# A change to a kernel

A Trainium2 kernel in raw Bass. Each change is traced through the code before it is run; then its result is given, and at the end why.

## The inputs

The reference program's inputs, by name, type and shape:

~~~text
x: float32 [6250, 256]
src: int32 [100000]
dst: int32 [100000]
L0_gnn_W_self: float32 [256, 256]
L0_gnn_W_neigh: float32 [256, 256]
L0_gnn_b: float32 [256]
L0_ffn_gamma: float32 [256]
L0_ffn_beta: float32 [256]
L0_ffn_Wr: float32 [256, 8]
L0_ffn_br: float32 [8]
L0_ffn_W1: float32 [8, 256, 512]
L0_ffn_b1: float32 [8, 512]
L0_ffn_W2: float32 [8, 512, 256]
L0_ffn_b2: float32 [8, 256]
~~~

## The kernel

This version passes the check below. Parts that the changes do not touch are left out, as marked.

~~~python
import math
from contextlib import ExitStack
import concourse.bass as bass
from concourse import mybir
P = 128
F32 = mybir.dt.float32
I32 = mybir.dt.int32
U32 = mybir.dt.uint32
ALU = mybir.AluOpType
ACT = mybir.ActivationFunctionType
AX = mybir.AxisListType
EPS = 1e-5
GT = 4
GS = 4
LC = 7
CHUNKS = (3, *[LC] * 6, 4)
AHEAD = 5
XF = 3
XP = 6
XR = 9
XW = 3
XY = 6
CONSTS = 16
EMPTY = 18
SHARE = 17 * P
RAW = 6
DENSE_BLOCKS = (0, 3, 6, 9, 18, 27, 47)
DENSE_GAP = (1.25, 2.3)
MERGE_CLAIMS = ((28, 12), (32, 16), (36, 20), (40, 24), (44, 28))
LAST_CLAIM = 40
MERGES_BESIDE = (3, 3, 3, 2, 2, 2, 2, 2)
TILES_BEHIND = 2
MERGE_BUFFERS = 15
MERGE_SEMS = 4
STAGE_BUFFERS = 3
FIRST_LIST = 8
LIST_STEP = 4
FINISH_GAP = (3.45, 3.18)
TILE_GAP = 1.75
BLOCK_STEPS = {"turn": (0, 0), "copy": (1, 0), "product": (2, 1), "x1": (3, 1), "root": (3, 1), "normal": (4, 2),
               "store": (4, 2), "second": (5, 2), "turn_normal": (5, 3), "copy_normal": (6, 3), "router": (7, 4),
               "choose": (8, 4), "shares": (8, 4), "place": (9, 5), "slots": (10, 5), "count": (11, 6), "list": (12, 6),
               "scatter": (13, 7)}
TILE_STEPS = {"turn": (0, 0), "copy": (1, 0), "hidden": (2, 1), "bias": (3, 1), "gelu": (3, 1), "result": (4, 2),
              "weigh": (5, 2), "store": (7, 4), "add": (9, 5)}
DENSE_STEPS = {"hidden": (0, 0), "bias": (1, 0), "gelu": (1, 0), "result": (2, 1), "sum": (3, 1)}
def plan(NB, NG, NE):
    done_at = []
    for n in range(NB - 1):
        g = int((NG * GT * P * math.sqrt((NB - 1 - n) / NB) - 1024) // (GT * P))
        done_at.append(NG - 1 - max(g, 0))
    done_at.append(NG - 1)
    late = NB - 5
    block_at = {step: [] for step in BLOCK_STEPS}
    for n in range(NB):
        if n == NB - 1:
            first = NG + 1
        else:
            first = max(done_at[n] + 2, AHEAD + math.ceil(FINISH_GAP[0] * min(n, FIRST_LIST + LIST_STEP) + FINISH_GAP[1] * max(n - FIRST_LIST - LIST_STEP, 0)), block_at["turn"][-1] + 3 if n else 0)
        if n >= late:
            first = max(first, *(block_at[step][-1] - at[1] for step, at in BLOCK_STEPS.items()))
            if n == late:
                first = max(first, block_at["choose"][-1] + 1 - BLOCK_STEPS["product"][1])
        for step, at in BLOCK_STEPS.items():
            block_at[step].append(first + at[n >= late])
    placed = [n + 1 - sum(d <= n for d in DENSE_BLOCKS) for n in range(NB)]
    lists = []
    for n in [*range(FIRST_LIST, NB - 8, LIST_STEP), NB - 7, NB - 5]:
        lists.append((n, 2 * placed[n] - (NE - 1)))
    lists.append((NB - 3, 2 * placed[NB - 3] + NE * (P - 1) // P))
    runs, tight, list_of = [], [], []
    at = 0.0
    for d, n in enumerate(DENSE_BLOCKS):
        for e in range(NE):
            at = max(at + DENSE_GAP[FIRST_LIST + LIST_STEP <= n < late], block_at["copy_normal"][n] + 1)
            runs.append((at, False, NE * d + e))
    at = 0.0
    for c, (n, upto) in enumerate(lists):
        ready = max(block_at["scatter"][n], block_at["list"][n]) + 2
        for j in range(len(tight), upto):
            tight.append(c >= len(lists) - 5)
            if tight[-1]:
                gap = 1.0 if len(tight) > 1 and tight[-2] else TILE_STEPS["bias"][0] + 1 - TILE_STEPS["hidden"][1]
            at = max(at + (gap if tight[-1] else TILE_GAP), ready)
            list_of.append(c)
            runs.append((at + TILE_STEPS["hidden"][tight[-1]], True, j))
    for i in range(TILES_BEHIND):
        runs[i - TILES_BEHIND] = (NG + i, True, len(tight) - TILES_BEHIND + i)
    order = []
    dense_at = {step: [] for step in DENSE_STEPS}
    tile_at = {step: [] for step in TILE_STEPS}
    slot = 0
    for at, is_tile, i in sorted(runs):
        slot = max(slot + 1, math.ceil(at))
        order.append((is_tile, i))
        if is_tile:
            for step, off in TILE_STEPS.items():
                tile_at[step].append(slot - TILE_STEPS["hidden"][tight[i]] + off[tight[i]])
        else:
            for step, off in DENSE_STEPS.items():
                dense_at[step].append(slot + off[DENSE_BLOCKS[i // NE] >= late])
    tile_at["add"] = [max(tile_at["add"][:j + 1]) for j in range(len(tight))]
    merges = []
    at = 0
    claimed = [(lists[[n for n, _ in lists].index(n)][1], upto) for n, upto in MERGE_CLAIMS]
    for tiles, upto in (*claimed, (lists[-1][1] - NE, LAST_CLAIM), (lists[-1][1], NB - 3)):
        at = max(at, tile_at["add"][tiles - 1] + 4)
        for m in range(len(merges) and merges[-1][0] + 1, upto + 1):
            if m not in DENSE_BLOCKS:
                merges.append((m, tiles, at if tiles < lists[-1][1] - NE and at < NG else None))
                at += 2
    return done_at, block_at, dense_at, lists, tile_at, list_of, order, merges
def build(nc, x, src, dst, w_self, w_neigh, b_gnn, gamma, beta, w_r, b_r, w1, b1, w2, b2, out):
    NP, D = x.shape
    NB = NP // P
    NT = src.shape[1]
    NG = NT // GT
    DK = D // P
    NE, _, H = w1.shape
    HK = H // P
    R = D + 1
    NJ_ALL = (2 * NP + NE * (P - 1)) // P
    CAP = 3 * SHARE
    FILLS = NE * SHARE // (2 * P)
    first_of = [sum(CHUNKS[:c]) for c in range(len(CHUNKS) + 1)]
    LC_N = len(CHUNKS)
    assert CAP >= NP + P and NE * SHARE % (2 * P) == 0
    assert first_of[-1] == NB and NG % GS == 0 and NJ_ALL <= P and DK == 2 and NE == 8
    done_at, block_at, dense_at, lists, tile_at, list_of, order, merges = plan(NB, NG, NE)
    NJ = len(list_of)
    EARLY = NE * len(DENSE_BLOCKS)
    UNITS = EARLY + NJ
    STAGE_MERGES = len([at for n, tiles, at in merges if at is not None])
    merge_buffer = [i % STAGE_BUFFERS if i < STAGE_MERGES else (i - STAGE_MERGES) % MERGE_BUFFERS for i in range(len(merges))]
    merge_use = [merge_buffer[:i].count(merge_buffer[i]) for i in range(len(merges))]
    unit_of_tile = [order.index((True, j)) for j in range(NJ)]
    unit_of_dense = [order.index((False, u)) for u in range(EARLY)]
    rank = [n - sum(d < n for d in DENSE_BLOCKS) for n in range(NB)]
    for d, n in enumerate(DENSE_BLOCKS):
        assert n + 2 >= NB or dense_at["sum"][NE * d] < block_at["choose"][n + 2]
        assert d < 1 or dense_at["hidden"][NE * d - 1] <= block_at["copy_normal"][n]
    for step, of_tile in (("hidden", "hidden"), ("bias", "bias"), ("gelu", "gelu"), ("result", "result"), ("sum", "weigh")):
        slots_of = [tile_at[of_tile][i] if is_tile else dense_at[step][i] for is_tile, i in order]
        assert all(slots_of[i] < slots_of[i + 1] or order[i][0] and order[i + 1][0] and slots_of[i] == slots_of[i + 1]
                   for i in range(UNITS - 1))
    DENSE = max(block_at["router"][NB - 1], tile_at["hidden"][-1] + 1)
    END = max(tile_at["add"][-1] + 1, DENSE + NE + 1)
    table = nc.dram_tensor("feature_table", [NP, D], F32, kind="Internal").ap()
    expert_out = nc.dram_tensor("expert_out", [NE * CAP + EMPTY * P, D], F32, kind="Internal").ap()
    rows_tab = nc.dram_tensor("expert_rows", [NE * CAP + EMPTY * P, R], F32, kind="Internal").ap()
    def load_values(engine, row, most, **check):
        return nc.values_load_multi_w_load_instructions(row, engines=[engine], min_val=0, max_val=most, **check)[1]
    unchecked = {"skip_runtime_bounds_check_because": "worked out on the chip from node numbers, within these bounds"}
    with ExitStack() as ctx:
        def sb(name, shape, dt=F32):
            return ctx.enter_context(nc.sbuf_tensor(name, shape, dt))
        def sem(name):
            return ctx.enter_context(nc.semaphore(name))
        bank = [ctx.enter_context(nc.psum_tensor(f"bank{i}", [P, 512], F32)) for i in range(8)]
        turned_b, hidden_b, result_b, sums_b, product_b, small_b = bank[2:8]
        heap = sb("heap", [P, NB * D])
        xs = heap[:, :].rearrange("p (b d) -> p b d", b=NB)
        w2_sb = heap[:, 0:HK * NE * D].rearrange("p (k e d) -> p k e d", k=HK, e=NE)
        behind = HK * NE * D
        w1_of = [heap[:, behind + s * DK * H:behind + (s + 1) * DK * H].rearrange("p (k h) -> p k h", k=DK) for s in range(XW)]
        behind += XW * DK * H
        hid = [heap[:, behind + s * H:behind + (s + 1) * H].rearrange("p (k t) -> p k t", k=HK) for s in range(2)]
        assert behind + 2 * H <= NB * D
        agg = sb("agg", [P, NB + 1, D + 1])
        ring = sb("ring", [P, GS * GT, D + 1])
        onehot = sb("onehot", [P, GS, GT, P])
        onehot_flat = onehot[:, :, :, :].rearrange("p a b c -> p (a b c)")
        sums_again = onehot_flat[:, GT * P:GT * P + D]
        ws_sb = sb("ws_sb", [P, DK, D])
        wn_sb = sb("wn_sb", [P, DK, D])
        bg_sb = sb("bg_sb", [P, D])
        wr_sb = sb("wr_sb", [P, DK, NE])
        br_sb = sb("br_sb", [P, NE])
        gb_sb = sb("gb_sb", [P, 2, DK])
        b1_sb = sb("b1_sb", [P, NE, HK])
        b2_sb = sb("b2_sb", [P, NE, D])
        ident = sb("ident", [P, P])
        upper = sb("upper", [P, P])
        ones = sb("ones", [P, P])
        iota = sb("iota", [P, P])
        iota_p = sb("iota_p", [P, 1])
        slots_of = sb("slots_of", [P, NB, 2], I32)
        slot_1 = sb("slot_1", [P, 2], I32)
        slot_2 = sb("slot_2", [P, 2], I32)
        caps = sb("caps", [P, NE + 1])
        rows_128 = sb("rows_128", [1, P])
        half = sb("half", [P, 2])
        signs = sb("signs", [P, 2])
        eps_1 = sb("eps_1", [P, 1])
        eps_2 = sb("eps_2", [P, 1])
        empty_row = sb("empty_row", [P, R])
        src_sb = sb("src_sb", [P, NT], I32)
        dst_i = sb("dst_i", [P, NT], I32)
        inside = sb("inside", [P, NT])
        target = sb("target", [P, NT])
        idx = sb("idx", [P, 1], I32)
        base_i = sb("base_i", [P, NG], I32)
        block_i = sb("block_i", [1, NG], I32)
        in_first = sb("in_first", [P, NG])
        base_f = in_first[0:1, :]
        in_second = sb("in_second", [P, NG])
        n_missed = sb("n_missed", [P, 2])
        missed_i = sb("missed_i", [1, 1], I32)
        fine = sb("fine", [1, 2])
        claim = sb("claim", [1, NB - 1])
        stats = sb("stats", [P, NB, 6])
        mv = sb("mv", [P, NB, 2])
        rstd = sb("rstd", [P, NB])
        nmr = sb("nmr", [P, NB])
        xf = [sb(f"xf{s}", [P, D]) for s in range(XF)]
        ff = [sb(f"ff{s}", [P, D]) for s in range(XF)]
        rows = [sb(f"rows{s}", [P, 2, R]) for s in range(XP)]
        sums_t = [sb(f"sums_t{s}", [P, 2 * DK, P]) for s in range(2)]
        normal_t = [sb(f"normal_t{s}", [P, DK, P]) for s in range(2)]
        ninv = [sb(f"ninv{s}", [P, 1]) for s in range(2)]
        nstats = [sb(f"nstats{s}", [P, 6]) for s in range(2)]
        nmv = [sb(f"nmv{s}", [P, 2]) for s in range(2)]
        nscale = [sb(f"nscale{s}", [P, 1]) for s in range(2)]
        logits = [sb(f"logits{s}", [P, NE]) for s in range(2)]
        top = [sb(f"top{s}", [P, NE]) for s in range(2)]
        top_i = [sb(f"top_i{s}", [P, NE], U32) for s in range(2)]
# ... lines 227 to 265 left out
        small_in, dst_in, src_in, w2_in = (sem(n) for n in ("small_in", "dst_in", "src_in", "w2_in"))
        x_in = [sem(f"x_in{c}") for c in range(LC_N)]
        consts, agg_zero, ring_ones = (sem(n) for n in ("consts", "agg_zero", "ring_ones"))
        var_ready, root_ready, stats_ready, feat_ready = (sem(n) for n in ("var_ready", "root_ready", "stats_ready", "feat_ready"))
# ... lines 270 to 282 left out
                def one(n):
                    return sem(f"{name}_{n}")
                def ring_of(n, depth):
                    return [sem(f"{name}_{n}{s}") for s in range(depth if planned else 1)]
# ... lines 287 to 326 left out
            def nth(self, n):
                return rank[n] if self.planned else n
            def unit(self, j):
                return unit_of_tile[j] if self.planned else j
            def slot(self, n, depth):
                return n % depth if self.planned else 0
            def use(self, n, depth):
                return n // depth + 1 if self.planned else n + 1
            def freed(self, n, depth):
                return max(n - depth + 1, 0) if self.planned else n
# ... lines 337 to 342 left out
        LAST = NB - 1
        block = ctx.enter_context(nc.Block())
        def group_row(t, i):
            if GS <= t < RAW:
                return rows[2 * (t - GS) + i // 2][:, i % 2, :]
            return ring[:, (t if t < GS else t - RAW + GS) % GS * GT + i, :]
        def nodes(t, b):
            return t[bass.ds(b * P, P), :]
        def blocks_in(t, step, ahead=0):
            return [n for n in range(NB) if block_at[step][n] - ahead == t]
        def routed_in(t, step):
            return [n for n in blocks_in(t, step) if n < LAST and n not in DENSE_BLOCKS]
        def tiles_in(t, step, ahead=0):
            return [j for j in range(NJ) if tile_at[step][j] - ahead == t]
        def early_in(t, step, ahead=0):
            return [u for u in range(EARLY) if dense_at[step][u] - ahead == t]
        def merges_in(t, ahead=0):
            return [i for i in range(STAGE_MERGES) if merges[i][2] - ahead == t]
        def merges_beside(e):
            return range(STAGE_MERGES + sum(MERGES_BESIDE[:e]), min(STAGE_MERGES + sum(MERGES_BESIDE[:e + 1]), len(merges)))
        def tiles_put(hold, S, count):
            if S.planned:
                for k in range(2):
                    hold(S.y_put[k], 16 * ((count + 1 - k) // 2))
            else:
                hold(S.y_put[0], 16 * count)
        def x1_of(S, n):
            return agg[:, NB - 1 - n, 0:D] if S.planned else agg[:, bass.ds(n, 1), 0:D].rearrange("p o d -> p (o d)")
        def slots_at(S, n):
            return slots_of[:, NB - 1 - n, :] if S.planned else slot_1[:, :]
        def dense_in(t):
            return [e for e in range(NE) if DENSE + e == t]
        list_at = {n: c for c, (n, upto_n) in enumerate(lists)}
        @block.sync
        def _(sp):
            def hold(s, v):
                if isinstance(v, int) and v == 0:
                    return
                sp.wait_ge(s, v)
                if not isinstance(v, int):
                    sp.sem_inc(gate_sp, 1)
            sp.dma_start(dst_i[:, :], dst).then_inc(dst_in, 16)
            x_v, table_v = (t.rearrange("(b p) d -> p b d", p=P) for t in (x, table))
            sp.dma_start(src_sb[:, :], src).then_inc(src_in, 16)
            for c in range(0, LC_N, 2):
                s = slice(first_of[c], first_of[c + 1])
                sp.dma_start(xs[:, s, :], x_v[:, s, :]).then_inc(x_in[c], 16)
            for c in range(LC_N):
                s = slice(first_of[c], first_of[c + 1])
                sp.wait_ge(feat_ready, first_of[c + 1])
# ... lines 393 to 401 left out
            sp.dma_start(out[NP:NP + P, :], empty_row[:, 0:D]).then_inc(trash_out, 16)
            sp.wait_ge(table_out, 16 * LC_N)
            def load_nodes(S, n, b):
                s = S.slot(n, XF)
                hold(S.x1_set, S.freed(n, XF))
                sp.dma_start(xf[s][:, :], nodes(x, b)).then_inc(S.node_in[s], 16)
                sp.dma_start(ff[s][:, :], nodes(table, b)).then_inc(S.node_in[s], 16)
            def store_merged(i):
                k = merge_buffer[i]
                sp.wait_ge(merged, i + 1)
                sp.dma_start(nodes(out, NB - 1 - merges[i][0]), merge_b[k][:, 0:D]).then_inc(x_in[k] if k < STAGE_BUFFERS else d_out, 16)
            def all_placed(S, n):
                if S.planned:
                    for m in range(max(rank[n] - XP + 1, 0), rank[n] + 1):
                        sp.wait_ge(S.scattered[m % XP], 32 * (m // XP + 1))
                else:
                    sp.wait_ge(S.scattered[0], 32 * (n + 1))
            def close_lists(S, n_lists):
                sp.wait_ge(S.listed, n_lists)
                for e0 in range(0, NE, 4):
                    ends = load_values(mybir.EngineType.SP, end_i[0:1, e0:e0 + 4], NE * CAP - P, **unchecked)
                    for end in ends:
                        sp.dma_start(rows_tab[bass.ds(end, P), :], empty_row[:, :]).then_inc(S.ends_out, 16)
                sp.wait_ge(S.ends_out, 16 * NE)
            def load_early_w1(u):
                w = unit_of_dense[u] % XW
                hold(main.hidden, main.freed(unit_of_dense[u], XW))
                for k in range(DK):
                    sp.dma_start(w1_of[w][:, k, :], w1[u % NE, k * P:(k + 1) * P, :]).then_inc(main.w1_in[w], 16)
            def store_dense(d):
                sp.wait_ge(d_sum, 2 * NE * (d + 1))
                sp.dma_start(nodes(out, NB - 1 - DENSE_BLOCKS[d]), x1_of(main, DENSE_BLOCKS[d])).then_inc(d_out, 16)
            def load_rows(S, j):
                s = S.slot(j, XR)
                hold(S.y_set, S.freed(j, XR))
                at, = load_values(mybir.EngineType.SP, list_i[0:1, bass.ds(j, 1), 1], NE * CAP + (EMPTY - 1) * P, **unchecked)
                sp.dma_start(row[s][:, :], rows_tab[bass.ds(at, P), :]).then_inc(S.row_in[s], 16)
            def load_w1_of(S, j):
                w = S.slot(S.unit(j), XW)
                hold(S.hidden, S.freed(S.unit(j), XW))
                e, = load_values(mybir.EngineType.SP, list_i[0:1, bass.ds(j, 1), 0], NE - 1, **unchecked)
                for k in range(DK):
                    sp.dma_start(w1_of[w][:, k, :], w1[bass.ds(e, 1), k * P:(k + 1) * P, :].rearrange("o p h -> p (o h)")).then_inc(S.w1_in[w], 16)
            def store_rows(S, j):
                if S.planned:
                    tiles_put(hold, S, max(j - 1, 0))
                else:
                    hold(S.y_put[0], 16 * j)
                hold(S.y_set, j + 1)
                if S.planned and j == 0:
                    sp.wait_ge(trash_out, 16 * (FILLS + EMPTY + 1))
                at, = load_values(mybir.EngineType.SP, list_i[0:1, bass.ds(j, 1), 1], NE * CAP + (EMPTY - 1) * P, **unchecked)
                sp.dma_start(expert_out[bass.ds(at, P), :], y_out[S.slot(j, XY)][:, :]).then_inc(S.y_put[S.slot(j, 2)], 16)
            load_nodes(main, 0, NB - 1)
            seen = -1
            for t in range(END):
                if t in range(1, 2 * HK, 2):
                    k = t // 2
                    sp.wait_ge(summed, t)
                    sp.dma_start(w2_sb[:, k, :, :], w2[:, k * P:(k + 1) * P, :].rearrange("e p d -> p e d")).then_inc(w2_in, 16)
                if t == 2 * HK + 1:
                    sp.wait_ge(summed, t)
                    sp.dma_start(b1_sb[:, :, :], b1).then_inc(w2_in, 16)
                    sp.dma_start(b2_sb[:, :, :], b2.broadcast_to([P, NE * D]).rearrange("p (e d) -> p e d", e=NE)).then_inc(w2_in, 16)
                if 2 * HK + 2 <= t < 2 * HK + 2 + EMPTY:
                    i = t - (2 * HK + 2)
                    sp.dma_start(rows_tab[NE * SHARE + i * P:NE * SHARE + (i + 1) * P, :], empty_row[:, :]).then_inc(trash_out, 16)
                for i in range(FILLS):
                    if t == 2 * HK + 2 + i // 2:
                        two = expert_out[2 * P * i:2 * P * (i + 1), :].rearrange("(p c) d -> p c d", c=2)
                        sp.dma_start(two, empty_row[:, 0:D].unsqueeze(1).broadcast_to([P, 2, D])).then_inc(trash_out, 16)
                for j in tiles_in(t, "store"):
                    store_rows(main, j)
                for i in merges_in(t, -1):
                    store_merged(i)
                for n in blocks_in(t, "turn", 2):
                    if n:
                        load_nodes(main, n, NB - 1 - n)
                for u in early_in(t, "hidden", 2):
                    load_early_w1(u)
                for u in early_in(t, "sum", -1):
                    if u % NE == NE - 1 and DENSE_BLOCKS[u // NE] < LAST - 1:
                        store_dense(u // NE)
                for j in tiles_in(t, "hidden", 2):
                    load_w1_of(main, j)
                for j in tiles_in(t, "turn", 2):
                    c = list_of[j]
                    if c > seen:
                        if c == len(lists) - 1:
                            sp.wait_ge(trash_out, 16 * (FILLS + EMPTY + 1))
                        all_placed(main, lists[c][0])
                        if c == len(lists) - 1:
                            close_lists(main, c + 1)
                        sp.wait_ge(main.listed, c + 1)
                        seen = c
                    load_rows(main, j)
            if DENSE_BLOCKS[-1] == LAST - 1:
                sp.wait_ge(added, NG)
                store_dense(len(DENSE_BLOCKS) - 1)
            for i in range(STAGE_MERGES, len(merges)):
                store_merged(i)
            sp.wait_ge(d_sum, 2 * (EARLY + NE))
            sp.dma_start(nodes(out, 0), agg[:, 0, 0:D]).then_inc(d_out, 16)
            for k in range(STAGE_BUFFERS):
                sp.wait_ge(x_in[k], 16 * (merge_buffer.count(k) + 1))
            sp.wait_ge(d_out, 16 * (len(DENSE_BLOCKS) + 1 + len([k for k in merge_buffer if k >= STAGE_BUFFERS])))
            sp.wait_ge(miss_ready, 1)
            n_miss = sp.value_load(missed_i[0:1, 0:1], min_val=0, max_val=2 * NT * P)
            with sp.If(n_miss > 0):
                sp.dma_start(dst_i[:, :], dst).then_inc(dst_in, 16)
                sp.wait_ge(edges_done, 1)
                for i in range(EMPTY):
                    sp.dma_start(rows_tab[NE * CAP + i * P:NE * CAP + (i + 1) * P, :], empty_row[:, :]).then_inc(trash_out, 16)
                load_nodes(again, 0, 0)
                with sp.Fori(1, NB) as n:
                    load_nodes(again, n, n)
                all_placed(again, NB - 1)
                close_lists(again, 1)
                sp.wait_ge(trash_out, 16 * (FILLS + 2 * EMPTY + 1))
                load_rows(again, 0)
                load_w1_of(again, 0)
                store_rows(again, 0)
                with sp.Fori(1, NJ_ALL) as j:
                    load_rows(again, j)
                    load_w1_of(again, j)
                    store_rows(again, j)
                def merge_again(n):
                    hold(merged, n + (len(merges) + 1))
                    sp.dma_start(nodes(out, n), again_b[:, 0:D]).then_inc(edges_done, 16)
                    hold(edges_done, n * 16 + 17)
                merge_again(0)
                with sp.Fori(1, NB) as n:
                    merge_again(n)
        @block.gpsimd
        def _(pool):
            def hold(s, v):
                if isinstance(v, int) and v == 0:
                    return
                pool.wait_ge(s, v)
                if not isinstance(v, int):
                    pool.sem_inc(gate_pool, 1)
            precise = {"allow_small_or_imprecise_dtypes": True}
            pool.memset(ones[:, :], 1.0).then_inc(consts, 1)
            pool.iota(iota[:, :], [[1, P]], base=0, channel_multiplier=0, **precise).then_inc(consts, 1)
            pool.iota(iota_p[:, :], [[0, 1]], base=0, channel_multiplier=1, **precise).then_inc(consts, 1)
            pool.iota(caps[:, :], [[SHARE, NE + 1]], base=0, channel_multiplier=0, **precise).then_inc(consts, 1)
            pool.iota(rows_128[:, :], [[P, P]], base=0, channel_multiplier=0, **precise).then_inc(consts, 1)
            pool.memset(half[:, :], 0.5).then_inc(consts, 1)
            pool.memset(signs[:, 0:1], 0.5).then_inc(consts, 1)
            pool.memset(signs[:, 1:2], -0.5).then_inc(consts, 1)
            pool.memset(eps_1[:, :], EPS).then_inc(consts, 1)
            pool.memset(eps_2[:, :], EPS * EPS).then_inc(consts, 1)
            pool.memset(empty_row[:, :], 0.0).then_inc(consts, 1)
            pool.memset(placed_so_far[:, :], 0.0).then_inc(consts, 1)
            pool.memset(handed[:, :], 0.0).then_inc(consts, 1)
            pool.memset(upto[:, :], 0.0).then_inc(consts, 1)
            pool.wait_ge(consts, 1)
            pool.affine_select(out=ident[:, :], in_=ones[:, :], compare_op=ALU.is_equal, fill=0.0,
                               base=0, pattern=[[-1, P]], channel_multiplier=1).then_inc(consts, 1)
            pool.affine_select(out=upper[:, :], in_=ones[:, :], compare_op=ALU.is_gt, fill=0.0,
                               base=0, pattern=[[1, P]], channel_multiplier=-1).then_inc(consts, 1)
            pool.memset(ring[:, :, D:D + 1], 1.0).then_inc(ring_ones, 1)
            for s in range(2 * (RAW - GS)):
                pool.memset(rows[s][:, :, D:D + 1], 1.0).then_inc(ring_ones, 1)
            def clear(lo, hi):
                for b in range(lo, hi):
                    pool.memset(agg[:, b, :], 0.0).then_inc(agg_zero, 1)
            def gather(t):
                g, q = NG - 1 - t, t % GS
                if t >= RAW:
                    pool.wait_ge(summed, (t - GS if t - GS >= RAW else t - RAW) + 1)
                if t >= GS:
                    pool.wait_ge(gathered[q], 16 * GT * (t // GS))
                for i in range(GT):
                    k = g * GT + i
                    pool.indirect_dma_start(group_row(t, i)[:, 0:D], None, x if t < RAW else table,
                                            bass.IndirectOffsetOnAxis(src_sb[:, k:k + 1], 0)).then_inc(gathered[q], 16)
            def scatter_rows(S, n):
                s = S.slot(S.nth(n), XP)
                hold(S.second, S.nth(n) + 1)
                hold(S.rows_set, S.nth(n) + 1)
                for c in range(2):
                    pool.indirect_dma_start(rows_tab, bass.IndirectOffsetOnAxis(slots_at(S, n)[:, c:c + 1], 0),
                                            rows[s][:, c, :], None).then_inc(S.scattered[s], 16)
            def take_rows(i):
                n, tiles, at = merges[i]
                k = merge_buffer[i]
                if k >= STAGE_BUFFERS:
                    pool.wait_ge(summed, NG)
                else:
                    pool.wait_ge(x_in[k], 16 * (merge_use[i] + 1))
                pool.wait_ge(taken[i % MERGE_SEMS], 32 * (i // MERGE_SEMS))
                tiles_put(hold, main, tiles)
                for c in range(2):
                    pool.indirect_dma_start(merge_b[k][:, c * D:(c + 1) * D], None, expert_out[0:NE * SHARE, :],
                                            bass.IndirectOffsetOnAxis(slots_at(main, n)[:, c:c + 1], 0)).then_inc(taken[i % MERGE_SEMS], 16)
            cleared = NB + 1 - (LC_N - 2) * LC
            clear(0, cleared)
            pool.wait_ge(src_in, 16)
            pool.wait_ge(ring_ones, 1 + 2 * (RAW - GS))
            for c in range(LC_N - 2):
                if c < RAW:
                    gather(c)
                pool.wait_ge(stats_ready, c + 2)
                clear(cleared + c * LC, cleared + (c + 1) * LC)
            pool.wait_ge(table_out, 16 * LC_N)
            for t in range(END):
                if RAW <= t < NG:
                    gather(t)
                for n in routed_in(t, "scatter"):
                    scatter_rows(main, n)
                for i in merges_in(t):
                    take_rows(i)
            for i in range(STAGE_MERGES, len(merges)):
                take_rows(i)
            pool.wait_ge(miss_ready, 1)
            n_miss = pool.value_load(missed_i[0:1, 0:1], min_val=0, max_val=2 * NT * P)
            with pool.If(n_miss > 0):
                pool.wait_ge(dst_in, 32)
                pool.memset(ring[:, 0, D:D + 1], 1.0).then_inc(ring_ones, 1)
                with pool.Fori(0, NT) as t:
                    pool.wait_ge(m_sum, NB * t + 1)
                    pool.tensor_copy(idx[:, 0:1], src_sb[:, bass.ds(t, 1)]).then_inc(m_idx, 1)
                    pool.wait_ge(m_idx, t + 1)
                    pool.sem_inc(gate_pool, 1)
                    pool.indirect_dma_start(ring[:, 0, 0:D], None, table,
                                            bass.IndirectOffsetOnAxis(idx[:, 0:1], 0)).then_inc(m_gathered, 16)
                scatter_rows(again, 0)
                with pool.Fori(1, NB) as n:
                    scatter_rows(again, n)
                pool.wait_ge(again.y_put[0], 16 * NJ_ALL)
                def take_again(n):
                    hold(edges_done, n * 16 + 1)
                    pool.tensor_copy(slot_2[:, :], slots_of[:, bass.ds(NB - 1 - n, 1), :].rearrange("p o c -> p (o c)")).then_inc(m_idx, 1)
                    hold(m_idx, n + (NT + 1))
                    for c in range(2):
                        pool.indirect_dma_start(again_b[:, c * D:(c + 1) * D], None, expert_out,
                                                bass.IndirectOffsetOnAxis(slot_2[:, c:c + 1], 0)).then_inc(m_gathered, 16)
                take_again(0)
                with pool.Fori(1, NB) as n:
                    take_again(n)
        @block.scalar
        def _(act):
            def hold(s, v):
                if isinstance(v, int) and v == 0:
                    return
                act.wait_ge(s, v)
                if not isinstance(v, int):
                    act.sem_inc(gate_act, 1)
            x_v = x.rearrange("(b p) d -> p b d", p=P)
            for c in range(1, LC_N, 2):
                s = slice(first_of[c], first_of[c + 1])
                act.dma_start(xs[:, s, :], x_v[:, s, :]).then_inc(x_in[c], 16)
            act.wait_ge(consts, CONSTS)
            def root_of(c):
                lo, hi = first_of[c], first_of[c + 1]
                act.wait_ge(var_ready, c + 1)
                act.activation(rstd[:, lo:hi], mv[:, lo:hi, 1], ACT.Sqrt, bias=eps_1[:, 0:1]).then_inc(root_ready, 1)
            def raw_root_of(t):
                lo, hi = t * GT, (t + 1) * GT
                act.wait_ge(var_ready, LC_N + t + 1)
                act.activation(rstd[:, lo:hi], mv[:, lo:hi, 1], ACT.Sqrt, bias=eps_1[:, 0:1]).then_inc(root_ready, 1)
            def raw_normal(t):
                act.wait_ge(stats_ready, LC_N + t + 1)
                for i in range(t * GT, (t + 1) * GT):
                    r = group_row(t, i - t * GT)[:, 0:D]
                    last = act.activation(r, r, ACT.Identity, bias=nmr[:, i:i + 1], scale=rstd[:, i:i + 1])
                last.then_inc(feat_ready, 1)
            root_of(0)
            for c in range(LC_N):
                lo, hi = first_of[c], first_of[c + 1]
                act.wait_ge(stats_ready, c + 1)
                for b in range(lo, hi):
                    act.activation(xs[:, b, :], xs[:, b, :], ACT.Identity, bias=nmr[:, b:b + 1],
                                   scale=rstd[:, b:b + 1]).then_inc(feat_ready, 1)
                    if b == (lo + hi) // 2 and c + 1 < LC_N:
                        root_of(c + 1)
                if c == LC_N - 2:
                    raw_root_of(0)
                    raw_root_of(1)
            raw_normal(0)
            raw_normal(1)
            raw_root_of(2)
            raw_root_of(3)
            raw_normal(2)
            raw_normal(3)
            for t in range(4, RAW):
                raw_root_of(t)
                raw_normal(t)
            def copy_sums(S, n):
                hold(S.produced, S.freed(n, 2))
                hold(S.sums_turned, n + 1)
                act.copy(sums_t[S.slot(n, 2)][:, :, :], sums_b[:, :].rearrange("p (k t) -> p k t", k=2 * DK)).then_inc(S.sums_copied, 1)
            def root(S, n):
                s = S.slot(n, 2)
                hold(S.moments, n + 1)
                act.activation(nscale[s][:, :], nmv[s][:, 1:2], ACT.Sqrt, bias=eps_2[:, 0:1], scale=1.0 + EPS).then_inc(S.root, 1)
            def second_row(S, n):
                s = S.slot(S.nth(n), XP)
                hold(S.normal, n + 1)
                act.copy(rows[s][:, 1, 0:D], rows[s][:, 0, 0:D]).then_inc(S.second, 1)
            def copy_normal(S, n):
                hold(S.routed, S.freed(n, 2))
                hold(S.normal_turned, n + 1)
                if S.planned and n == 0:
                    act.wait_ge(small_in, 16 * 7)
                to = normal_t[S.slot(n, 2)]
                if S.planned and n in DENSE_BLOCKS:
                    to = dense_t
                    d = DENSE_BLOCKS.index(n)
                    hold(S.hidden, unit_of_dense[NE * d - 1] + 1 if d else 0)
                for k in range(DK):
                    last = act.activation(to[:, k, :], sums_b[:, k * P:(k + 1) * P], ACT.Identity,
                                          bias=gb_sb[:, 1, k:k + 1], scale=gb_sb[:, 0, k:k + 1])
                last.then_inc(S.normal_copied, 1)
            def shares(S, n):
                s = S.slot(n, 2)
                hold(S.lead_set, n + 1)
                act.activation(share[s][:, :], lead[s][:, :], ACT.Tanh, scale=0.5).then_inc(S.shared, 1)
            def copy_row(S, j):
                s = S.slot(j, 2)
                if not S.planned or j >= 2:
                    hold(S.hidden, unit_of_tile[j - 2] + 1 if S.planned else j)
                hold(S.row_turned, j + 1)
                for k in range(DK):
                    last = act.activation(row_t[s][:, k, :], turned_b[:, k * P:(k + 1) * P], ACT.Identity,
                                          bias=gb_sb[:, 1, k:k + 1], scale=gb_sb[:, 0, k:k + 1])
                last.then_inc(S.row_copied, 1)
            def gelu(S, u):
                s = S.slot(u, 2)
                hold(S.biased, u + 1)
                act.activation(hid[s], hid[s], ACT.Gelu).then_inc(S.gelu, 1)
            def load_w1(e):
                w = (UNITS + e) % XW
                for k in range(DK):
                    act.dma_start(w1_of[w][:, k, :], w1[e, k * P:(k + 1) * P, :]).then_inc(main.w1_in[w], 16)
            def w1_behind(u):
                if u >= UNITS - XW:
                    act.wait_ge(main.hidden, u + 1)
                    load_w1(u + XW - UNITS)
            def dense_gelu(e):
                act.wait_ge(d_biased, e + 1)
                act.activation(hid[e % 2], hid[e % 2], ACT.Gelu).then_inc(d_gelu, 1)
                if e + XW < NE:
                    act.wait_ge(d_hidden, e + 1)
                    load_w1(e + XW)
            for t in range(END):
                for n in blocks_in(t, "copy"):
                    copy_sums(main, n)
                for n in blocks_in(t, "copy_normal"):
                    if n < NB - 5:
                        copy_normal(main, n)
                for j in tiles_in(t, "copy"):
                    copy_row(main, j)
                for u in early_in(t, "gelu"):
                    gelu(main, unit_of_dense[u])
                    w1_behind(unit_of_dense[u])
                for j in tiles_in(t, "gelu"):
                    gelu(main, main.unit(j))
                    w1_behind(main.unit(j))
                for n in blocks_in(t, "copy_normal"):
                    if n >= NB - 5:
                        copy_normal(main, n)
                for n in blocks_in(t, "shares"):
                    shares(main, n)
                for e in dense_in(t):
                    dense_gelu(e)
                for n in blocks_in(t, "root"):
                    root(main, n)
                for n in routed_in(t, "second"):
                    second_row(main, n)
            act.wait_ge(miss_ready, 1)
            n_miss = act.value_load(missed_i[0:1, 0:1], min_val=0, max_val=2 * NT * P)
            with act.If(n_miss > 0):
                act.wait_ge(edges_done, 1)
                def finish_again(n):
                    copy_sums(again, n)
                    root(again, n)
                    second_row(again, n)
                    copy_normal(again, n)
                    shares(again, n)
                def tile_again(j):
                    copy_row(again, j)
                    gelu(again, j)
                finish_again(0)
                with act.Fori(1, NB) as n:
                    finish_again(n)
                tile_again(0)
                with act.Fori(1, NJ_ALL) as j:
                    tile_again(j)
        @block.tensor
        def _(pe):
            def hold(s, v):
                if isinstance(v, int) and v == 0:
                    return
                pe.wait_ge(s, v)
                if not isinstance(v, int):
                    pe.sem_inc(gate_pe, 1)
            pe.sem_inc(m_sum, 1)
            pe.wait_ge(consts, CONSTS)
            pe.wait_ge(base_ready, 1)
            pe.matmul(product_b[:, 0:NG], ones[0:1, :], base_f, start=True, stop=True).then_inc(base_bc, 1)
            pe.wait_ge(ring_ones, 1 + 2 * (RAW - GS))
            def turn(to, rows_of):
                for k in range(DK):
                    last = pe.transpose(to[:, k * P:(k + 1) * P], rows_of[:, k * P:(k + 1) * P], ident[:, :])
                return last
            def group(t):
                q = t % GS
                pe.wait_ge(hot_ready, t + 1)
                if t < RAW:
                    pe.wait_ge(feat_ready, NB + t + 1)
                pe.wait_ge(gathered[q], 16 * GT * (t // GS + 1))
# ... lines 815 to 847 left out
            def turn_normal(S, n):
                hold(S.normal, n + 1)
                hold(S.sums_copied, issued["sums"] if S.planned else n + 1)
                issued["normal"] += 1
                turn(sums_b, rows[S.slot(S.nth(n), XP)][:, 0, :]).then_inc(S.normal_turned, 1)
            def router(S, n):
                hold(S.normal_copied, n + 1)
                hold(S.x1_set, issued["product"] if S.planned else n + 1)
                issued["router"] += 1
                t = dense_t if S.planned and n in DENSE_BLOCKS else normal_t[S.slot(n, 2)]
                for k in range(DK):
                    last = pe.matmul(product_b[:, 0:NE], t[:, k, :], wr_sb[:, k, :],
                                     start=(k == 0), stop=(k == DK - 1))
                last.then_inc(S.routed, 1)
            def place(S, n):
                hold(S.chosen, n + 1)
                hold(S.acc_set, S.freed(S.nth(n), 1))
                if S.planned:
                    hold(S.c_list, max(20 * issued["count"] - 19, 0))
                pe.matmul(small_b[:, D + 16:D + 16 + NE], upper[:, :], both[S.slot(n, 2)][:, :], start=True, stop=False)
                pe.matmul(small_b[:, D + 16:D + 16 + NE], ones[:, :], placed_so_far[:, :], start=False, stop=True).then_inc(S.placed, 1)
            def count(S, c, n):
                pe.wait_ge(S.acc_set, S.nth(n) + 1)
                if c:
                    pe.wait_ge(S.listed, c)
                issued["count"] += 1
                pe.matmul(small_b[0:1, D + 32:D + 32 + NE], ones[:, 0:1], placed_so_far[:, :], start=True, stop=True).then_inc(S.counted, 1)
            def turn_row(S, j):
                hold(S.row_in[S.slot(j, XR)], 16 * S.use(j, XR))
                hold(S.row_copied, S.freed(j, 1))
                turn(turned_b, row[S.slot(j, XR)]).then_inc(S.row_turned, 1)
            def hidden(S, u, turned):
                w = S.slot(u, XW)
                hold(S.w1_in[w], 16 * DK * S.use(u, XW))
                hold(S.biased, S.freed(u, 1))
                for c in range(HK):
                    for k in range(DK):
                        last = pe.matmul(hidden_b[:, c * P:(c + 1) * P], w1_of[w][:, k, c * P:(c + 1) * P],
                                         turned[:, k, :], start=(k == 0), stop=(k == DK - 1))
                last.then_inc(S.hidden, 1)
            def hidden_of_rows(S, j):
                hold(S.row_copied, j + 1)
                hidden(S, S.unit(j), row_t[S.slot(j, 2)])
            def result_free(i):
                if i:
                    is_tile, k = order[i - 1]
                    if is_tile:
                        pe.wait_ge(main.c_y, k + 1)
                    else:
                        pe.wait_ge(d_sum, 2 * (k + 1))
# ... lines 898 to 909 left out
            def early_result(u):
                hold(main.gelu, unit_of_dense[u] + 1)
                result_free(unit_of_dense[u])
                for k in range(HK):
                    last = pe.matmul(result_b[:, 0:D], hid[unit_of_dense[u] % 2][:, k, :], w2_sb[:, k, u % NE, :],
                                     start=(k == 0), stop=(k == HK - 1))
                last.then_inc(main.result, 1)
# ... lines 917 to 930 left out
            def dense_result(e):
                pe.wait_ge(d_gelu, e + 1)
                if e == 0:
                    result_free(UNITS)
                if e >= 2:
                    pe.wait_ge(d_sum, 2 * (EARLY + e - 1))
                for k in range(HK):
                    last = pe.matmul(dense_result_b[e % 2][:, 0:D], hid[e % 2][:, k, :], w2_sb[:, k, e, :],
                                     start=(k == 0), stop=(k == HK - 1))
                last.then_inc(d_result, 1)
# ... lines 941 to 981 left out
            with pe.If(n_miss > 0):
                pe.wait_ge(ring_ones, 2 + 2 * (RAW - GS))
                with pe.Fori(0, NT) as t:
                    pe.wait_ge(m_gathered, 16 * (t + 1))
# ... lines 986 to 992 left out
                def finish_again(n):
                    turn_sums(again, n, n)
                    product(again, n)
                    turn_normal(again, n)
                    router(again, n)
                    place(again, n)
                def tile_again(j):
                    turn_row(again, j)
                    hidden_of_rows(again, j)
                    results(again, j)
# ... lines 1003 to 1011 left out
        def _(dve):
            def hold(s, v):
                if isinstance(v, int) and v == 0:
                    return
                dve.wait_ge(s, v)
                if not isinstance(v, int):
                    dve.sem_inc(gate_dve, 1)
            links = [0]
            def link(ins):
                links[0] += 1
                ins.then_inc(chain, 1)
                dve.wait_ge(chain, links[0])
            def linker(s, first, count):
                done = [0]
                def after(ins):
                    done[0] += 1
                    assert done[0] <= count
                    ins.then_inc(s, 1)
                    hold(s, first + done[0])
                return after
# ... lines 1032 to 1034 left out
            def moments_of(c):
                lo, hi = first_of[c], first_of[c + 1]
                dve.wait_ge(x_in[c], 16)
                for b in range(lo, hi):
                    last = dve.bn_stats(stats[:, b, :], xs[:, b, :])
                link(last)
                for b in range(lo, hi):
                    last = dve.bn_aggr(mv[:, b, :], stats[:, b, :])
                last.then_inc(var_ready, 1)
            def raw_moments(t):
                lo, hi = t * GT, (t + 1) * GT
                dve.wait_ge(feat_ready, hi)
                dve.wait_ge(gathered[t % GS], 16 * GT * (t // GS + 1))
                for i in range(lo, hi):
                    last = dve.bn_stats(stats[:, i, :], group_row(t, i - lo)[:, 0:D])
                link(last)
                for i in range(lo, hi):
                    last = dve.bn_aggr(mv[:, i, :], stats[:, i, :])
                last.then_inc(var_ready, 1)
            moments_of(0)
            for c in range(LC_N):
                lo, hi = first_of[c], first_of[c + 1]
                if c + 1 < LC_N:
                    moments_of(c + 1)
                else:
# ... lines 1060 to 1065 left out
            def raw_scales(t):
                lo, hi = t * GT, (t + 1) * GT
                dve.wait_ge(root_ready, LC_N + t + 1)
                link(dve.reciprocal(rstd[:, lo:hi], rstd[:, lo:hi]))
                dve.scalar_tensor_tensor(out=nmr[:, lo:hi], in0=mv[:, lo:hi, 0], scalar=-1.0, in1=rstd[:, lo:hi],
                                         op0=ALU.mult, op1=ALU.mult).then_inc(stats_ready, 1)
            def one_hots(t):
                g, q = NG - 1 - t, t % GS
                if t >= GS:
                    dve.wait_ge(summed, t - GS + 1)
                dve.tensor_tensor(onehot[:, q, :, :], iota[:, :].unsqueeze(1).broadcast_to([P, GT, P]),
                                  target[:, g * GT:(g + 1) * GT].unsqueeze(2).broadcast_to([P, GT, P]),
                                  ALU.is_equal).then_inc(hot_ready, 1)
# ... lines 1079 to 1115 left out
            def add_sums(t, blk):
                g = NG - 1 - t
                dve.wait_ge(summed, t + 1)
                if t:
                    dve.wait_ge(added, t)
                for n, mask in ((0, in_first), (1, in_second)):
                    a = agg[:, bass.ds(blk + n, 1), :].rearrange("p o d -> p (o d)")
                    last = dve.scalar_tensor_tensor(out=a, in0=bank[t % 2][:, 0:D + 1], scalar=mask[:, g:g + 1],
                                                    in1=a, op0=ALU.mult, op1=ALU.add)
                last.then_inc(added, 1)
# ... lines 1126 to 1150 left out
            def normal(S, n):
# ... lines 1152 to 1157 left out
                if S.planned and n == 0:
                    dve.wait_ge(summed, RAW)
                if S.planned and n - 1 in DENSE_BLOCKS:
                    hold(S.normal_turned, n)
# ... lines 1162 to 1236 left out
            def merge_claim(k):
                link(dve.scalar_tensor_tensor(out=fresh[:, :], in0=handed[:, :], scalar=float(P), in1=snap[:, k, :],
                                              op0=ALU.mult, op1=ALU.is_lt))
                link(dve.tensor_reduce(late[:, k:k + 1], fresh[:, :], AX.X, ALU.add))
            def share_claim():
                k = len(MERGE_CLAIMS)
                link(dve.tensor_scalar(fresh[:, :], small_b[0:1, D + 32:D + 32 + NE], float(SHARE - P), None, ALU.is_gt))
                link(dve.tensor_reduce(late[:, k:k + 1], fresh[:, :], AX.X, ALU.add))
                link(dve.scalar_tensor_tensor(out=fresh[:, :], in0=first_pass[:, :], scalar=float(P), in1=snap[:, k, :],
                                              op0=ALU.mult, op1=ALU.is_lt))
                dve.tensor_scalar(late[:, k + 2:k + 3], rest_upto[:, 0:1], float(lists[-1][1] - lists[-2][1] - NE), None, ALU.is_gt)
                link(dve.tensor_reduce(late[:, k + 1:k + 2], fresh[:, :], AX.X, ALU.add))
                link(dve.tensor_reduce(late[:, k + 3:k + 4], late[:, 0:k + 3], AX.X, ALU.add))
                dve.tensor_tensor(missed_i[:, :], late[:, k + 3:k + 4], n_missed[0:1, 1:2], ALU.add).then_inc(miss_ready, 1)
            def add_rows(i):
                k = merge_buffer[i]
                m = merge_b[k]
                after = linker(halved, i, 1)
                dve.wait_ge(taken[i % MERGE_SEMS], 32 * (i // MERGE_SEMS + 1))
                after(dve.tensor_tensor(m[:, 0:D], m[:, 0:D], m[:, D:2 * D], ALU.add))
                dve.tensor_tensor(m[:, 0:D], m[:, 0:D], x1_of(main, merges[i][0]), ALU.add).then_inc(merged, 1)
            def expert(j):
                return load_values(mybir.EngineType.DVE, list_i[0:1, bass.ds(j, 1), 0], NE - 1, **unchecked)[0]
            def hidden_bias(S, u, e):
                hold(S.result, S.freed(u, 2))
                hold(S.hidden, u + 1)
                dve.tensor_tensor(hid[S.slot(u, 2)], hidden_b[:, :].rearrange("p (k t) -> p k t", k=HK),
                                  b1_sb[:, bass.ds(e, 1), :].rearrange("p o k -> p (o k)").unsqueeze(2).broadcast_to([P, HK, P]),
                                  ALU.add).then_inc(S.biased, 1)
            def weighted(S, j, e):
                y = y_out[S.slot(j, XY)]
                after = linker(S.c_y, j, 1)
                tiles_put(hold, S, S.freed(j, XY))
                hold(S.result, S.unit(j) + 1)
                after(dve.tensor_tensor(y[:, :], result_b[:, 0:D], b2_sb[:, bass.ds(e, 1), :].rearrange("p o d -> p (o d)"),
                                        ALU.add))
                dve.tensor_scalar(y[:, :], y[:, :], row[S.slot(j, XR)][:, D:D + 1], None, ALU.mult).then_inc(S.y_set, 1)
# ... lines 1274 to 1294 left out
            def dense_bias(e):
                if e == 0:
                    dve.wait_ge(main.result, UNITS)
                if e >= 2:
                    dve.wait_ge(d_result, e - 1)
                dve.wait_ge(d_hidden, e + 1)
                dve.tensor_tensor(hid[e % 2], dense_hidden_b[e % 2][:, :].rearrange("p (k t) -> p k t", k=HK),
                                  b1_sb[:, e, :].unsqueeze(2).broadcast_to([P, HK, P]), ALU.add).then_inc(d_biased, 1)
            def dense_sum(e):
                y = x1_of(main, LAST)
                dve.wait_ge(d_sum, 2 * (EARLY + e))
                dve.scalar_tensor_tensor(out=y, in0=b2_sb[:, e, :], scalar=spread[1][:, e:e + 1], in1=y,
                                         op0=ALU.mult, op1=ALU.add).then_inc(d_sum, 1)
                dve.wait_ge(d_sum, 2 * (EARLY + e) + 1)
                dve.wait_ge(d_result, e + 1)
                dve.scalar_tensor_tensor(out=y, in0=dense_result_b[e % 2][:, 0:D], scalar=spread[1][:, e:e + 1], in1=y,
                                         op0=ALU.mult, op1=ALU.add).then_inc(d_sum, 1)
            def group_sums(t):
                hold(main.sums_turned, len([n for n in range(LAST) if block_at["turn"][n] <= t]))
                beside = [u for u in range(EARLY) if DENSE_BLOCKS[u // NE] == LAST - 1 and dense_at["sum"][u] <= t]
                if beside:
                    dve.wait_ge(d_sum, 2 * (beside[-1] + 1))
                add_sums(t - 1, window_of.pop(t - 1))
            of_tile, window_of = {}, {}
            for t in range(END):
                if t == NG:
                    group_sums(t)
                if t < NG:
                    if t % GS == 0:
                        g = NG - 1 - t
                        windows = load_values(mybir.EngineType.DVE, block_i[0:1, g - GS + 1:g + 1], NB - 1, **unchecked)
                        for i in range(GS):
                            window_of[t + i] = windows[GS - 1 - i]
                    if t + 2 < RAW:
                        raw_moments(t + 2)
                    if t + 2 < NG:
                        one_hots(t + 2)
                    if t + 2 < RAW:
                        raw_scales(t + 2)
                if t == 3:
# ... lines 1335 to 1412 left out
                def finish_again(n):
                    degrees(again, n, n)
                    x1_sums(again, n)
                    normal(again, n)
                    choose(again, n)
                    slots(again, n, n)
                def tile_again(j):
                    e = expert(j)
                    hidden_bias(again, j, e)
                    weighted(again, j, e)
# ... lines 1423 to 1430 left out
                def merge_again(n):
                    hold(m_gathered, n * 32 + (16 * NT + 32))
                    dve.tensor_tensor(again_b[:, 0:D], again_b[:, 0:D], again_b[:, D:2 * D], ALU.add).then_inc(halved, 1)
                    hold(halved, n + (len(merges) + 1))
                    dve.tensor_tensor(again_b[:, 0:D], again_b[:, 0:D], x1_of(again, n), ALU.add).then_inc(merged, 1)
# ... lines 1436 to 1438 left out
def kernel(x, src, dst, L0_gnn_W_self, L0_gnn_W_neigh, L0_gnn_b, L0_ffn_gamma, L0_ffn_beta, L0_ffn_Wr, L0_ffn_br,
# ... lines 1440 to 1447 left out
    def columns(a, fill):
        whole = np.full(e_pad, fill, a.dtype)
        whole[:len(a)] = a
        return np.ascontiguousarray(whole.reshape(-1, P).T)
# ... lines 1452 to 1462 left out
    for name, a in arrays.items():
        a = np.ascontiguousarray(a)
        feeds[f"in_{name}"] = a
        args[name] = nc.dram_tensor(f"in_{name}", a.shape, mybir.dt.from_np(a.dtype), kind="ExternalInput").ap()
    out = nc.dram_tensor("out", (n_pad + P, d), F32, kind="ExternalOutput").ap()
# ... lines 1468 to 1471 left out
~~~

## The check

Each version is built for the chip and then run in the instruction-level simulator with its race detector on. The run must end, and the outputs must be finite and agree with the reference within bounds. A version can fail by a data race, a semaphore race, a deadlock, NaN or inf, wrong values, a read of memory that it has not written, or a refusal by the build. The simulator fills memory that was never written with NaN and refuses most reads of bytes that still belong to an earlier tile.

## Change 1, to the kernel above

~~~diff
--- before.py
+++ after.py
@@ -23,7 +23,7 @@
 CONSTS = 16
 EMPTY = 18
 SHARE = 17 * P
-RAW = 6
+RAW = 7
 DENSE_BLOCKS = (0, 3, 6, 9, 18, 27, 47)
 DENSE_GAP = (1.25, 2.3)
 MERGE_CLAIMS = ((28, 12), (32, 16), (36, 20), (40, 24), (44, 28))
@@ -604,6 +604,8 @@
                     gather(c)
                 pool.wait_ge(stats_ready, c + 2)
                 clear(cleared + c * LC, cleared + (c + 1) * LC)
+            for t in range(LC_N - 2, RAW):
+                gather(t)
             pool.wait_ge(table_out, 16 * LC_N)
             for t in range(END):
                 if RAW <= t < NG:
~~~

### Trace

1. The diff, in order.
 - `RAW = 6` becomes 7. This touches `group_row`, `gather`, the `ring_ones` counts, the bounds of `raw_moments`, `one_hots`/`raw_scales` and `raw_normal`, the test in `group`, and `summed, RAW` in `normal`.
 - The added Pool loop `for t in range(LC_N - 2, RAW): gather(t)` sits before the `table_out` wait. It touches `rows`, `gathered` and `x`.

2. Which gathers run? `CHUNKS` has 8 entries summing to 49, so LC_N = 8 and NB = 49. The old loop has c = 0..5 and issues gathers 0..5. The added loop is `range(6, 7)`, so gather(6) runs once. The main loop then starts at 7. Nothing is skipped or repeated.

3. Where does group 6 land? `rows[2 * (t - GS) + i // 2]` gives rows[4] for i = 0, 1 and rows[5] for i = 2, 3. XP = 6, so both exist. The memset loop `range(2 * (RAW - GS))` now covers rows[0..5] column D. Pool and PE both wait for `ring_ones` 1 + 6 = 7, equal to the one ring memset plus six. In the miss branch PE waits for 8, which one more ring memset supplies.

4. Do ring slots collide later? For t >= 7 the slot is (t - 3) % 4.
 - t = 7 takes slot 0 and waits `summed` 1 (group 0).
 - t = 8 and 9 take slots 1 and 2 and wait 2 and 3.
 - t = 10 takes slot 3; 10 - 4 = 6 is below 7, so it waits t - RAW + 1 = 4 (group 3).
 - t = 11 takes slot 0 and waits 8 (group 7).
 
 From there each wait names t - 4, the previous owner, through NG - 1. Each reuse has its reader's completion.

5. The `gathered` counts still go by q = t % 4. Gather 6 has q = 2 and first waits 64, which is gather 2's four DMAs. Readers wait 64 * 2 = 128. Gather 7 (q = 3) waits 64, gather 8 (q = 0) waits 128. Each semaphore has only one group in flight. The Trainium skill's DMA page says that only the full increment shows all data landed, and full counts are what readers hold for.

6. Does the seventh raw group clobber live statistics? `raw_moments(6)` uses columns 24..27 and waits `feat_ready` 28, meaning that blocks 0..27 were normalised. ACT has then finished with those `mv`, `nmr` and `rstd` columns. DVE links stats to aggregation. `raw_root_of(6)` waits `var_ready` 15 = 8 + 7; `raw_scales(6)` waits `root_ready` 15; `raw_normal(6)` waits `stats_ready` 15. PE's group 6 waits `feat_ready` 49 + 7 = 56. In-place normalisation follows the moments read through this chain.

7. Can this chain lock up? DVE reaches `raw_moments(6)` at t = 4, then `one_hots(6)` waits `summed` 3, then `raw_scales(6)` runs. Group 2 needs `raw_normal(2)`, fed by DVE at t = 0. ACT's `raw_normal(5)` is fed by DVE at t = 3. Gather 6 stands ahead of the `table_out` wait and needs only gather 2. ACT now enters its main loop one DVE trip later. Does DVE need an ACT block step before then? `first` is at least AHEAD = 5 and ACT's copy comes at first + 1, so no block work falls at t <= 4. The t = 3 body is partly left out; the printed block schedule supplies no dependency there.

8. When are rows[4] and rows[5] reused? `normal(main, 0)` waits `summed, RAW`, now 7, so PE has finished group 6. Later `normal` calls follow on DVE, and `second_row` follows `normal` by semaphore. The step for block 0 is at least 5 + 4 = 9; group 6's one-hot was made at DVE t = 4, so that wait can be met. The middle of `normal` is left out; the printed wait is enough for the first reuse.

9. Is the source right? Gather 6 reads `x`, the raw input, and is normalised in rows; `t < RAW` selects this consistently in `gather` and `group`. Gather 7 reads `table` only after `table_out` 128. SP's w2 loads over the heap also follow `table_out`, and raw groups do not read the heap.

10. Operands stay legal: SBUF rows, at existing sizes, with no new allocation. The riskiest access is gather 6 into rows[4..5], closed on reuse by `dve.wait_ge(summed, RAW)` and on first use by the seven `ring_ones`. The t >= 7 ring mapping is closed by its two-case `summed` wait. No fault emerged from the printed lines, so a pass is forecast, with the left-out parts as the remaining risk.

Verdict before the run: it passes the check (chance of passing: 90 in 100).

### Result

The version passed the check. It also gave the right result on a Trainium2 chip.

## Why change 1 passed

A near version deadlocked:

~~~text
DeadlockException: Deadlock detected!
simulate(): machine quiescent with 40 timeline(s) still parked — deadlock:
  core 0 I-17845: parked on SemWait { wait: SyncWait { sync_type: semaphore, id: 129, ant_name: Some("gathered2"), wait_mode: sem_ge_imm, wait_value: Some(128), wait_reg: None }, receive_overhead_ns: 7 }
  core 0 I-4186: parked on SemWait { wait: SyncWait { sync_type: semaphore, id: 129, ant_name: Some("gathered2"), wait_mode: sem_ge_imm, wait_value: Some(128), wait_reg: None }, receive_overhead_ns: 8 }
[cut]
~~~

From that version to this one:

~~~diff
--- before.py
+++ after.py
@@ -605,4 +605,6 @@
                 pool.wait_ge(stats_ready, c + 2)
                 clear(cleared + c * LC, cleared + (c + 1) * LC)
+            for t in range(LC_N - 2, RAW):
+                gather(t)
             pool.wait_ge(table_out, 16 * LC_N)
             for t in range(END):
~~~

With `RAW = 7` the easiest break is the handoff between two loops on Pool. The first issues raw groups inside `for c in range(LC_N - 2)`, which with LC_N = 8 gives only 0 to 5. The second takes `if RAW <= t < NG`, so it starts at 7. Group 6 would fall between them. The added `for t in range(LC_N - 2, RAW)` is `range(6, 7)` and issues `gather(6)` exactly once.

The near version lacked those two lines. Group 6 has q = 2, and `gathered2` then held only the 64 of group 2. `raw_moments(6)` waits 16 * 4 * 2 = 128. The next gather on that semaphore is group 10, which itself first waits 16 * 4 * (10 // 4) = 128, so nothing could supply the missing 64. The message shows two instructions parked on `gathered2` at 128. They are likely DVE's `raw_moments(6)` and Pool's `gather(10)`; the engines are not printed.

In the first kernel `RAW = 6` equalled LC_N - 2, so the loops met without a gap. The deciding rule comes from the code: each group below NG must be gathered once, because the waits count full groups. The remaining counts follow RAW: `ring_ones` 7, the ring reuse waits, and `summed, RAW` before the first `normal` overwrites a row buffer.

The trace in hindsight. Step 2 decided it: it ran both loops and found that group 6 is issued once, and step 5 recounted the 64 and 128 on its semaphore. Step 1 has one wrong detail: it lists `one_hots` among the bounds that `RAW` sets, but the printed call stands under `if t + 2 < NG`; no later step rests on it. Step 7 leaned on a partly left-out body at t = 3, and step 8 on `normal` with its middle left out. The passing run settles the doubt about a lock-up in the simulator, and the chip run gave the right result as well. The trace did not say what a missing `gather(6)` would do; the near version shows it.

To carry over. When a constant that splits work between two loops is raised, check that the first loop's own bound still reaches it, and that every index is issued once before the semaphore count its readers wait for.
